# Image filter, text encoder, windowed attention fusion with spiking feed-forward

A Trainium2 kernel in raw Bass, and a series of changes to it. Each change is traced through the code, then its result is given.

The kernel first filters eight images with an iterated flux and divergence scheme while four transformer layers run over the text, and stores the filtered images in `filtered`. It then works through the eight batches in pairs: `prepare` normalises `x`, `fuse_a` runs windowed attention with a sink term and adds the residual into `res`, and `fuse_f` runs a squared-ReLU feed-forward whose result goes through `spike_steps`. The tensor engine multiplies and transposes into PSUM, the scalar engine evacuates and applies activations, the vector engine does maxima, moments and residuals, gpsimd computes `rstd`, and the sync queue loads `x` and stores `res`. Each engine runs its own instruction stream, ordered against the others only by counted semaphores such as `f_sq`, `f_z` and `f_out`. Some of these are raised before the work starts so that the first waits on a free buffer can pass, and `chain` orders the vector engine against itself.

## The inputs

The reference program's inputs, by name, type and shape:

~~~text
x: float32 [8, 1, 256, 256]
x_txt: int32 [8, 128]
L0_tok_vector_field: float32 [256, 256, 2]
L0_tok_nabla_w: float32 [2, 1, 3, 3]
L0_tok_div_w: float32 [1, 2, 3, 3]
L0_txt_emb: float32 [8000, 256]
L0_txt_Wq: float32 [4, 256, 256]
L0_txt_Wk: float32 [4, 256, 256]
L0_txt_Wv: float32 [4, 256, 256]
L0_txt_Wc: float32 [4, 256, 256]
L0_txt_W1: float32 [4, 256, 1024]
L0_txt_b1: float32 [4, 1024]
L0_txt_W2: float32 [4, 1024, 256]
L0_txt_b2: float32 [4, 256]
L0_txt_g1: float32 [4, 256]
L0_txt_be1: float32 [4, 256]
L0_txt_g2: float32 [4, 256]
L0_txt_be2: float32 [4, 256]
L0_attn_sink_bias: float32 []
L0_attn_Wq: float32 [256, 256]
L0_attn_bq: float32 [256]
L0_attn_Wk: float32 [64, 256]
L0_attn_bk: float32 [64]
L0_attn_Wv: float32 [64, 256]
L0_attn_bv: float32 [64]
L0_attn_Wo: float32 [256, 256]
L0_attn_bo: float32 [256]
L0_ffn_W_fc: float32 [1024, 256]
L0_ffn_W_proj: float32 [256, 1024]
~~~

## The kernel

This version passes the check below. Parts that the changes do not touch are left out, as marked.

~~~python
from contextlib import ExitStack
import concourse.bass as bass
from concourse import mybir
F32 = mybir.dt.float32
BF16 = mybir.dt.bfloat16
I32 = mybir.dt.int32
U32 = mybir.dt.uint32
ALU = mybir.AluOpType
ACT = mybir.ActivationFunctionType
AX = mybir.AxisListType
P = 128
B, IMG = 8, 256
D, KC = 256, 2
SEQ = 128
VOCAB = 8000
LAYERS, TH, TKD, M = 4, 16, 16, 1024
MC = M // P
TOK = IMG + SEQ
TT = TOK // P
WIN, FH, FKV, HD = 64, 8, 2, 32
EPS = 1e-5
ITERS = 10
PAIRS = B // 2
RPP = IMG // 64
SLOTS = 2 * ITERS
HALF = 8
MASKED = -65536.0
STEPS = 5
SCALE_T = float(TKD) ** -0.5
SCALE_F = float(HD) ** -0.5
ORDER = [("A", 0), ("A", 1), ("F", 0), ("A", 2), ("F", 1), ("A", 3), ("F", 2), ("F", 3)]
SLOTS_IN = {"A": 3, "F": 2}
def build(nc, d, out):
    with ExitStack() as ctx:
        def sb(name, shape, dt=F32):
            return ctx.enter_context(nc.sbuf_tensor(name, shape, dt))
        def ps(name, shape, dt=F32):
            return ctx.enter_context(nc.psum_tensor(name, shape, dt))
        def sem(name):
            return ctx.enter_context(nc.semaphore(name))
        filtered = nc.dram_tensor("filtered", (2, B, IMG, IMG), F32, kind="Internal").ap()
# ... lines 42 to 128 left out
        def ringed(t):
            return t[:, 0:4 * (IMG + 2)].rearrange("p (r c) -> p r c", r=4)
# ... lines 131 to 149 left out
        names = [
# ... lines 151 to 159 left out
            "f_h_ps", "f_relu", "f_sq", "f_z_ps", "f_z", "f_out", "f_stat", "f_rstd", "f_eps",
            "chain",
            "gen_vf_in", "gen_free", "gen_o_in", "gen_tanh", "gen_u_done", "gen_halo_u", "gen_flux", "gen_halo_p", "gen_div",
            "gen_out", "gen_st", "gen_zero",
# ... lines 164 to 168 left out
        def _(sp):
# ... lines 170 to 173 left out
            for img in range(2):
                for comp in range(2):
                    sp.dma_start(vf[64 * img:64 * img + 64, comp], d["vf"][comp].rearrange("(p r) c -> p r c", r=RPP)).then_inc(s["l_img"], 16)
            for pair in range(PAIRS):
                sp.dma_start(o_all[:, pair], d["o"][2 * pair:2 * pair + 2].rearrange("b (p r) c -> (b p) r c", r=RPP)).then_inc(s["l_img"], 16)
            sp.dma_start(w_attn[:], d["w_attn"][0]).then_inc(s["l_attn"], 16)
# ... lines 180 to 189 left out
            with sp.If(which > 0):
                for k in range(2):
                    sp.dma_start(gen_vf[k], d["vf"][k].rearrange("(p r) c -> p r c", r=2)).then_inc(s["gen_vf_in"], 16)
                def ring_rows(t, done):
                    sp.dma_start(t[1:P, 0], t[0:P - 1, 2]).then_inc(done, 16)
                    sp.dma_start(t[0:P - 1, 3], t[1:P, 1]).then_inc(done, 16)
# ... lines 196 to 206 left out
                sp.wait_ge(s["gen_st"], 16 * B)
            def store_pair(l):
                sp.wait_ge(s["act_img"], l + 1)
                dst = filtered[0].rearrange("(a b) (p r) c -> a (b p) r c", b=2, r=RPP)
                dst = dst[l] if isinstance(l, int) else dst[bass.ds(l, 1)].rearrange("a p r c -> p (a r) c")
                sp.dma_start(dst, f_out[:]).then_inc(s["st_img"], 16)
            with sp.Fori(0, LAYERS - 1) as l:
                sp.wait_ge(s["pe_wc"], 4 * l + 4)
                sp.dma_start(w_attn[:], d["w_attn"][bass.ds(l + 1, 1)].rearrange("a p c n -> p (a c) n")).then_inc(s["l_attn"], 16)
                sp.wait_ge(s["pe_ff1"], 16 * l + 16)
                sp.dma_start(w1[:], d["w1"][bass.ds(l + 1, 1)].rearrange("a p c n -> p (a c) n")).then_inc(s["l_w1"], 16)
                sp.wait_ge(s["pe_ff2"], 4 * l + 4)
                sp.dma_start(w2[:], d["w2"][bass.ds(l + 1, 1)].rearrange("a p c n -> p (a c) n")).then_inc(s["l_w2"], 16)
                sp.wait_ge(s["h_ready"], 4 * l + 8)
                sp.dma_start(vecs[:], d["vecs"][bass.ds(l + 1, 1)].partition_broadcast(P).rearrange("p a v n -> p (a v) n")).then_inc(s["l_vec"], 16)
                sp.wait_ge(s["act_ff1"], 16 * l + 16)
                sp.dma_start(b1[:], d["b1"][bass.ds(l + 1, 1)].rearrange("a p m -> p (a m)")).then_inc(s["l_bc"], 16)
                store_pair(l)
            store_pair(LAYERS - 1)
            sp.wait_ge(s["st_img"], 16 * PAIRS + 16)
            out_v = out.rearrange("b (t p) n -> b p t n", p=P)
            def load_x(b, j):
                src = filtered[bass.ds(which, 1), bass.ds(b, 1)].rearrange("w b (t p) c -> p (w b t) c", p=P)
                sp.dma_start(x[:, j, 0:2], src).then_inc(l_x[j], 16)
            def store(b, j):
                sp.wait_ge(s["f_out"], b + 3)
                sp.dma_start(out_v[bass.ds(b, 1)].rearrange("b p t n -> p (b t) n"), res[:, j]).then_inc(s["st_out"], 16)
            for j in range(2):
                load_x(j, j)
            with sp.Fori(0, B // 2 - 1) as g:
                for j in range(2):
                    sp.wait_ge(s["f_y"], 2 * g + j + 2)
                    load_x(2 * g + 2 + j, j)
                for j in range(2):
                    store(2 * g + j, j)
            for j in range(2):
                store(B - 2 + j, j)
            sp.wait_ge(s["st_out"], 16 * B + 16)
        @block.gpsimd
        def _(pool):
            c = 0
            def const(ins):
                nonlocal c
                ins.then_inc(s["c_pool"], 1)
                c += 1
                pool.wait_ge(s["c_pool"], c)
# ... lines 253 to 265 left out
            for first in range(2):
                for half in range(2):
                    m = mask[64 * half:64 * half + 64, first]
                    const(pool.affine_select(out=m, in_=m, compare_op=ALU.is_gt, fill=MASKED, base=0, pattern=[[0, 4], [1, P]], channel_multiplier=-1))
                    const(pool.affine_select(out=m, in_=m, compare_op=ALU.is_ge, fill=MASKED, base=WIN, pattern=[[0, 4], [-1, P]], channel_multiplier=1))
                    if first and half == 0:
                        const(pool.affine_select(out=m, in_=m, compare_op=ALU.is_ge, fill=MASKED, base=-WIN, pattern=[[0, 4], [1, P]], channel_multiplier=0))
            const(pool.memset(v_f[:, :, :, HD:], 1.0))
            const(pool.memset(v[:], 0.0))
            const(pool.memset(ones_pad[:], 0.0))
            for o in range(2):
                const(pool.memset(ones_pad[:, o, TKD * o:TKD * o + TKD], 1.0))
            for t in (xnT[:, :, 0:WIN], kT_f[:, :, 0:WIN], p0[:, :, 0:1]):
                const(pool.memset(t, 0.0))
            const(pool.memset(u[:, :, IMG:], -1.0))
            pool.wait_ge(s["c_idx"], 1)
            for b in range(B):
                pool.indirect_dma_start(h[:, b, :], None, d["emb"], bass.IndirectOffsetOnAxis(ap=tok_idx[:, b:b + 1], axis=0)).then_inc(s["g_emb"], 16)
            with pool.Fori(0, 2 * LAYERS * PAIRS) as n:
                pool.wait_ge(s["dve_stat"], n + 1)
                pool.tensor_tensor(var_eps[:, 0:2], mv[:, 0:2, 1], eps_c[:, 0:2], ALU.add).then_inc(s["pool_eps"], 1)
                pool.wait_ge(s["pool_eps"], n + 1)
                pool.tensor_tensor(rstd[:, 0:2], var_eps[:, 0:2], pow_half[:, 0:2], ALU.pow).then_inc(s["pool_rstd"], 1)
            with pool.Fori(0, 2 * B) as n:
                pool.wait_ge(s["f_stat"], n + 1)
                pool.tensor_tensor(var_eps[:], mv[:, :, 1], eps_c[:, 0:TT], ALU.add).then_inc(s["f_eps"], 1)
                pool.wait_ge(s["f_eps"], n + 1)
                pool.tensor_tensor(rstd[:], var_eps[:], pow_half[:, 0:TT], ALU.pow).then_inc(s["f_rstd"], 1)
        N_CONST = 13 + 9 + 5 + 3 + 1
        @block.tensor
        def _(pe_):
            mm, tr = pe_.matmul, pe_.transpose
            def filter_slot(l, k):
                if k % 2 == 0:
                    pe_.wait_ge(s["act_tanh"], ITERS * l + k // 2 + 1)
                    mm(halo[:, 0], up_shift[:], u[:, 0, 0:IMG], start=True, stop=False)
                    mm(halo[:, 0], edge[:], ones[0:1, 0:IMG], start=False, stop=True).then_inc(s["pe_halo"], 1)
                else:
                    pe_.wait_ge(s["dve_flux"], ITERS * l + k // 2 + 1)
                    mm(halo[:, 1], down_shift[:], p1[:, RPP - 1], start=True, stop=True).then_inc(s["pe_halo"], 1)
            def turn_h(l, place, bank):
                what, i = ORDER[place]
                pe_.wait_ge(s["h_ready"] if what == "A" else s["dve_ln1"], 4 * l + i + 1)
                for t in range(2):
                    for c in range(KC):
                        last = tr(bank[:, D * c + P * t:D * c + P * t + P], h[:, 2 * i + t, P * c:P * c + P], ident[:])
                last.then_inc(s["pe_hT"], 1)
            def scores(l, i, n):
                t, g = n // 2, n % 2
                if n == 0:
                    pe_.wait_ge(s["act_q"], 4 * l + i + 1)
                if n == 1:
                    pe_.wait_ge(s["act_v"], 4 * l + i + 1)
                if n < 2:
                    pe_.wait_ge(s["act_k"], 8 * l + 2 * i + g + 1)
                for half in range(2):
                    last = mm(ps_s[g][:, 4 * half:4 * half + 4].rearrange("p h k -> p (h k)"), qT[:, g, P * t:P * t + P],
                              km[:, g, t, 4 * half:4 * half + 4].rearrange("p h k -> p (h k)"), start=True, stop=True)
                last.then_inc(s["pe_s"], 1)
            def turn_probs(l, i, n, done):
                pe_.wait_ge(s["act_exp"], 16 * l + 4 * i + n + 1)
                if n == 0:
                    pe_.wait_ge(s["dve_ff2"], 4 * l + done + 1)
                    pe_.wait_ge(s["dve_wc"], 4 * l + i + 1)
                for hh in range(HALF):
                    last = tr(t_heads[:, hh], prob[:, n % 2, hh], ident[:])
                last.then_inc(s["pe_pT"], 1)
            def attend(l, i, n):
                t, g = n // 2, n % 2
                pe_.wait_ge(s["act_pT"], 16 * l + 4 * i + n + 1)
                for den in range(2):
                    for o in range(2):
                        for j in range(4):
                            hh = 2 * j + o
                            w = ones_pad[:, o] if den else v[:, t, HALF * g + hh]
                            last = mm(sums[t][32 * j:32 * j + 32, D * den + P * g:D * den + P * g + P], w, probT[:, hh],
                                      start=(o == 0), stop=(o == 1), skip_group_check=True)
                if g == 1:
                    last.then_inc(s["pe_o"], 1)
            def project(dst, w, m):
                for c in range(KC):
                    last = mm(dst, w_attn[:, c, D * w + P * m:D * w + P * m + P], hT[:, c], start=(c == 0), stop=(c == KC - 1))
                return last
            def ff1(l, i, ms):
                for m in ms:
                    for c in range(KC):
                        last = mm(quad[(m // 2 + 1) % 4][:, D * (m % 2):D * (m % 2) + D], w1[:, c, P * m:P * m + P], hT[:, c], start=(c == 0), stop=(c == KC - 1))
                    if m % 2:
                        last.then_inc(s["pe_ff1"], 1)
            def head(l, place):
                what, i = ORDER[place]
                pe_.wait_ge(s["act_hT"], 8 * l + place + 1)
                if what == "A":
                    if i == 0:
                        pe_.wait_ge(s["l_attn"], 16 * l + 16)
                    project(quad[2][:, 0:D], 1, 0).then_inc(s["pe_k"], 1)
                    project(quad[1][:, 0:D], 0, 0)
                    project(quad[1][:, D:2 * D], 0, 1).then_inc(s["pe_q"], 1)
                else:
                    if i == 0:
                        pe_.wait_ge(s["l_w1"], 16 * l + 16)
                    ff1(l, i, range(4))
            def part_a(l, i, place, done, slot, after_f):
                if place == 0 or after_f:
                    head(l, place)
                if after_f:
                    filter_slot(l, slot)
                project(quad[3][:, 0:D], 1, 1).then_inc(s["pe_k"], 1)
                for t in range(2):
                    for c in range(KC):
# ... lines 376 to 445 left out
            def tile_turn(n, t):
                pe_.wait_ge(s["f_exp"], TT * n + t + 1)
                if t == 0:
                    pe_.wait_ge(s["f_v"], n + 1)
                for hh in range(FH):
                    last = tr(t_heads[:, hh], prob[:, t % 2, hh], ident[:])
                last.then_inc(s["f_pT_ps"], 1)
            def tile_attend(n, t):
                pe_.wait_ge(s["f_pT"], TT * n + t + 1)
                if t:
                    pe_.wait_ge(s["f_attn"], TT * n + t)
                for hh in range(FH):
                    for half in range(2):
                        last = mm(ps_m[WIN * half:WIN * half + WIN, 33 * hh:33 * hh + 33], probT[:, hh, WIN * half:WIN * half + WIN],
                                  v_f[:, 2 * t + half, hh // 4], start=True, stop=True)
                last.then_inc(s["f_o"], 1)
            def fuse_a(n, j):
                pe_.wait_ge(s["f_xn"], n + 1)
                for c in range(KC):
                    bank = ps_m if c == 0 else halo_flat
                    for t in range(TT):
                        last = tr(bank[:, P * t:P * t + P], xn[:, t, P * c:P * c + P], ident[:])
                last.then_inc(s["f_xnT_ps"], 1)
                pe_.wait_ge(s["f_xnT"], n + 1)
                for m in range(KC):
                    for c in range(KC):
                        last = mm(quad[m][:, 0:TOK], wq_f[:, c, P * m:P * m + P], xnT[:, c, WIN:], start=(c == 0), stop=(c == KC - 1))
                last.then_inc(s["f_q_ps"], 1)
                for m in range(FKV):
                    for c in range(KC):
                        last = mm(quad[2 + m][:, 0:TOK], wk_f[:, c, m], xnT[:, c, WIN:], start=(c == 0), stop=(c == KC - 1))
                last.then_inc(s["f_k_ps"], 1)
                pe_.wait_ge(s["f_z"], n - j + 1)
                pe_.wait_ge(s["f_y"], n + 1)
                for w in range(2 * TT):
                    for c in range(KC):
                        last = mm(ps_t[:, 0, 64 * w:64 * w + 64], xnT[:, c, WIN * w:WIN * w + P], wv_f[:, c], start=(c == 0), stop=(c == KC - 1))
                last.then_inc(s["f_v_ps"], 1)
                pe_.wait_ge(s["f_q"], n + 1)
                pe_.wait_ge(s["f_k"], n + 1)
                tile_scores(n, 0)
                tile_scores(n, 1)
                tile_turn(n, 0)
                tile_scores(n, 2)
                tile_attend(n, 0)
                tile_turn(n, 1)
                tile_attend(n, 1)
                tile_turn(n, 2)
                tile_attend(n, 2)
                pe_.wait_ge(s["f_attn"], TT * n + TT)
                for c in range(KC):
                    bank = ps_m if c == 0 else halo_flat
                    for t in range(TT):
                        last = tr(bank[:, P * t:P * t + P], attn_f[:, t, P * c:P * c + P], ident[:])
                last.then_inc(s["f_oT_ps"], 1)
                pe_.wait_ge(s["f_oT"], n + 1)
                for t in range(TT):
                    for c in range(KC):
                        last = mm(t_flat[:, D * t:D * t + D], attnT_f[:, c, P * t:P * t + P], wo_f[:, c], start=(c == 0), stop=(c == KC - 1))
                last.then_inc(s["f_y_ps"], 1)
            def fuse_f(n, j):
                pe_.wait_ge(s["f_xn2"], n + 1)
                for c in range(KC):
                    bank = ps_m if c == 0 else halo_flat
                    for t in range(TT):
                        last = tr(bank[:, P * t:P * t + P], xn2[:, j, t, P * c:P * c + P], ident[:])
                last.then_inc(s["f_xn2T_ps"], 1)
                pe_.wait_ge(s["f_xn2T"], n + 1)
                for m in range(MC):
                    if m >= 4:
                        pe_.wait_ge(s["f_relu"], MC * n + m - 3)
                    for c in range(KC):
                        last = mm(quad[m % 4][:, 0:TOK], w_fc[:, c, P * m:P * m + P], xn2T[:, c], start=(c == 0), stop=(c == KC - 1))
                    last.then_inc(s["f_h_ps"], 1)
                pe_.wait_ge(s["f_y"], n + 3 - j)
                for t in range(TT):
                    for m in range(MC):
                        if t == 0:
                            pe_.wait_ge(s["f_sq"], MC * n + m + 1)
                        if t == 0 and m == 0 and j == 1:
                            pe_.wait_ge(s["f_z"], n + 1)
                        last = mm(t_flat[:, D * t:D * t + D], hid_f[:, m, P * t:P * t + P], w_pr[:, m], start=(m == 0), stop=(m == MC - 1))
                last.then_inc(s["f_z_ps"], 1)
# ... lines 529 to 535 left out
        def _(act):
            A = act.activation
            pending = []
            def flush():
                while pending:
                    pending.pop(0)()
            def filter_slot(l, k):
                if k % 2 == 0:
                    return
                def later():
                    act.wait_ge(s["dve_div"], ITERS * l + k // 2 + 1)
                    if k < SLOTS - 1:
                        A(u[:, :, 0:IMG], fa, ACT.Tanh).then_inc(s["act_tanh"], 1)
                    else:
                        act.wait_ge(s["st_img"], 16 * l + 16)
                        A(f_out[:], fa, ACT.Copy, scale=2.0).then_inc(s["act_img"], 1)
                pending.append(later)
            def exps(l, i, n):
                act.wait_ge(s["dve_max"], 16 * l + 4 * i + n + 1)
                for hh in range(HALF):
                    last = A(prob[:, n % 2, hh], ps_s[n % 2][:, hh], ACT.Exp, bias=neg_max[:, n % 2, hh:hh + 1])
                last.then_inc(s["act_exp"], 1)
            def probs_out(l, i, n):
                act.wait_ge(s["pe_pT"], 16 * l + 4 * i + n + 1)
                A(probT[:].rearrange("p h k -> p (h k)"), t_flat, ACT.Copy).then_inc(s["act_pT"], 1)
            def h_out(l, place, bank):
                act.wait_ge(s["pe_hT"], 8 * l + place + 1)
                A(hT[:].rearrange("p c n -> p (c n)"), bank, ACT.Copy).then_inc(s["act_hT"], 1)
            def keys_out(l, i, g):
                act.wait_ge(s["pe_k"], 8 * l + 2 * i + g + 1)
                for hh in range(HALF):
                    last = A(km[:, g, :, hh], quad[2 + g][:, 0:D].rearrange("p (t k) -> p t k", t=2), ACT.Copy, scale=head_mask[:, hh:hh + 1])
                last.then_inc(s["act_k"], 1)
            def part_a(l, i, place, slot):
                n = 4 * l + i + 1
                keys_out(l, i, 0)
                act.wait_ge(s["pe_q"], n)
                A(qT[:].rearrange("p c n -> p (c n)"), quad[1], ACT.Copy, scale=SCALE_T).then_inc(s["act_q"], 1)
                flush()
                act.wait_ge(s["pe_v"], n)
# ... lines 576 to 613 left out
            with act.If(act.value_load(general[0:1, 0:1], min_val=0, max_val=1) > 0):
                own = gen_u[:, 1:3, 1:IMG + 1]
                def sigmoid(src, count):
                    act.wait_ge(s["gen_u_done"], count)
                    A(own, src, ACT.Tanh).then_inc(s["gen_tanh"], 1)
                    act.wait_ge(s["gen_tanh"], count)
                    A(own, own, ACT.Copy, scale=0.5, bias=0.5).then_inc(s["gen_u_done"], 1)
# ... lines 621 to 631 left out
            act.wait_ge(s["c_scaled"], 3)
            with act.Fori(0, LAYERS) as l:
                A(u[:, :, 0:IMG], o_all[:, bass.ds(l, 1)].rearrange("p a r c -> p (a r) c"), ACT.Tanh).then_inc(s["act_tanh"], 1)
                h_out(l, 0, ps_m[:])
                slot = 0
# ... lines 637 to 640 left out
            def tile_exps(n, t):
                act.wait_ge(s["f_max"], TT * n + t + 1)
                for hh in range(FH):
                    last = A(prob[:, t % 2, hh], ps_s[t % 2][:, hh], ACT.Exp, bias=neg_max[:, t, hh:hh + 1])
                last.then_inc(s["f_exp"], 1)
                A(sink_e[:, t], neg_max[:, t], ACT.Exp, bias=sink[:]).then_inc(s["f_sink"], 1)
            def tile_probs(n, t):
                act.wait_ge(s["f_pT_ps"], TT * n + t + 1)
                A(probT[:].rearrange("p h k -> p (h k)"), t_flat, ACT.Copy).then_inc(s["f_pT"], 1)
            def halves(dst, n_sem, n, done):
                act.wait_ge(n_sem, n + 1)
                A(dst[0], ps_m[:, 0:TOK], ACT.Copy)
                A(dst[1], halo_flat[:, 0:TOK], ACT.Copy).then_inc(done, 1)
            def fuse_a(n, j):
                halves([xnT[:, c, WIN:] for c in range(KC)], s["f_xnT_ps"], n, s["f_xnT"])
                act.wait_ge(s["f_q_ps"], n + 1)
                for m in range(KC):
                    for r in range(4):
                        last = A(qz[:, r, m], quad[m][:, 0:TOK], ACT.Identity, scale=row_mask[:, r:r + 1], bias=bq_m[:, m, r:r + 1])
                last.then_inc(s["f_q"], 1)
                act.wait_ge(s["f_k_ps"], n + 1)
                for m in range(FKV):
                    last = A(kT_f[:, m, WIN:], quad[2 + m][:, 0:TOK], ACT.Identity, bias=bk_f[:, m:m + 1])
                last.then_inc(s["f_k"], 1)
                tile_exps(n, 0)
                tile_exps(n, 1)
                tile_probs(n, 0)
                tile_probs(n, 1)
                tile_exps(n, 2)
                tile_probs(n, 2)
                halves([attnT_f[:, c] for c in range(KC)], s["f_oT_ps"], n, s["f_oT"])
            def fuse_f(n, j):
                halves([xn2T[:, c] for c in range(KC)], s["f_xn2T_ps"], n, s["f_xn2T"])
                for m in range(MC + j):
                    if m < MC:
                        act.wait_ge(s["f_h_ps"], MC * n + m + 1)
                        A(hid_f[:, m], quad[m % 4][:, 0:TOK], ACT.Relu).then_inc(s["f_relu"], 1)
                    if j and m:
                        act.wait_ge(s["f_relu"], MC * n + m)
                        A(hid_f[:, m - 1], hid_f[:, m - 1], ACT.Square).then_inc(s["f_sq"], 1)
                act.wait_ge(s["f_z_ps"], n + 1)
                act.wait_ge(s["f_out"], n + 1)
                A(y_in[:, j], t_flat[:, 0:TT * D], ACT.Copy).then_inc(s["f_z"], 1)
            with act.Fori(0, B // 2) as g:
                for j in range(2):
                    fuse_a(2 * g + j, j)
                for j in range(2):
                    fuse_f(2 * g + j, j)
        @block.vector
        def _(dve):
            chain = [0]
            def tick(ins):
                chain[0] += 1
                ins.then_inc(s["chain"], 1)
                return chain[0]
            def link(ins):
                dve.wait_ge(s["chain"], tick(ins))
            def restart():
                dve.wait_ge(s["chain"], chain[0])
                dve.sem_clear(s["chain"])
                chain[0] = 0
            tt, ts, stt = dve.tensor_tensor, dve.tensor_scalar, dve.scalar_tensor_tensor
            for free in (s["dve_ff2"], s["dve_wc"], s["f_z"], s["f_y"]):
                dve.sem_inc(free, 1)
            for free in (s["st_img"], s["st_out"]):
                dve.sem_inc(free, 16)
            dve.sem_inc(s["f_out"], 2)
            dve.wait_ge(s["l_tok"], 32)
            link(dve.tensor_copy(tok_f[:], tokens[:]))
            link(ts(tok_f[:], tok_f[:], float(-VOCAB), float(VOCAB - 1), ALU.max, ALU.min))
            link(ts(tok_neg[:], tok_f[:], 0.0, float(VOCAB), ALU.is_lt, ALU.mult))
            tt(tok_idx[:], tok_f[:], tok_neg[:], ALU.add).then_inc(s["c_idx"], 1)
            link(dve.memset(taps_std[:], 0.0))
            for at, val in ((4, -1.0), (7, 1.0), (13, -1.0), (14, 1.0), (19, -1.0), (22, 1.0), (30, -1.0), (31, 1.0)):
                link(dve.memset(taps_std[:, at:at + 1], val))
            dve.wait_ge(s["l_taps"], 32)
            link(tt(taps_diff[:], taps[:], taps_std[:], ALU.not_equal))
            link(dve.tensor_reduce(general_f[:], taps_diff[:], AX.X, ALU.max))
            dve.tensor_copy(general[:], general_f[:]).then_inc(s["c_general"], 1)
            dve.wait_ge(s["c_general"], 1)
            restart()
            with dve.If(dve.value_load(general[0:1, 0:1], min_val=0, max_val=1) > 0):
                def taps9(dst, src, at, more):
                    for k in range(9):
                        view = src[:, k // 3:k // 3 + 2, k % 3:k % 3 + IMG]
                        if k == 0 and not more:
                            link(ts(dst, view, taps[:, at:at + 1], None, ALU.mult))
                        else:
                            link(stt(dst, view, taps[:, at + k:at + k + 1], dst, ALU.mult, ALU.add))
                dve.sem_inc(s["gen_free"], 1)
                dve.sem_inc(s["gen_u_done"], 1)
                for t in (*gen_p, gen_u):
                    last = dve.memset(t, 0.0)
                    tick(last) if t is not gen_u else last.then_inc(s["gen_zero"], 1)
                dve.wait_ge(s["gen_zero"], 1)
                dve.wait_ge(s["gen_vf_in"], 32)
                restart()
                with dve.Fori(0, B) as b:
# ... lines 739 to 741 left out
                    with dve.Fori(0, ITERS) as it:
                        n = ITERS * b + it + 1
                        dve.wait_ge(s["gen_halo_u"], 32 * n)
                        for k in range(2):
                            taps9(gen_g[k], gen_u, 9 * k, False)
                            link(tt(gen_g[k], gen_g[k], gen_vf[k], ALU.mult))
                        link(tt(gen_g[0], gen_g[0], gen_g[1], ALU.add))
                        link(stt(gen_q, gen_g[0], -0.5, gen_q, ALU.mult, ALU.add))
                        link(ts(gen_q, gen_q, 0.0, None, ALU.max))
                        tick(tt(gen_p[0][:, 1:3, 1:IMG + 1], gen_q, gen_vf[0], ALU.mult))
                        tt(gen_p[1][:, 1:3, 1:IMG + 1], gen_q, gen_vf[1], ALU.mult).then_inc(s["gen_flux"], 1)
                        dve.wait_ge(s["gen_halo_p"], 64 * n)
                        taps9(gen_t, gen_p[0], 18, False)
                        taps9(gen_t, gen_p[1], 27, True)
                        tt(gen_w, gen_o, gen_t, ALU.subtract).then_inc(s["gen_div"], 1)
                        restart()
                    dve.wait_ge(s["gen_u_done"], (ITERS + 1) * (b + 1) + 1)
                    ts(gen_w, gen_w, 2.0, None, ALU.mult).then_inc(s["gen_out"], 1)
                    dve.wait_ge(s["gen_st"], 16 * b + 16)
                    dve.sem_inc(s["gen_free"], 1)
            dve.wait_ge(s["l_img"], 16 * 8)
            link(ts(vq[:], vf[:], 0.25, None, ALU.mult))
            dve.wait_ge(s["c_pool"], N_CONST)
            for hh in range(HALF):
                tick(dve.tensor_reduce(head_mask[:, hh:hh + 1], ident[:, TKD * hh:TKD * hh + TKD], AX.X, ALU.add))
            for r in range(4):
                tick(dve.tensor_reduce(row_mask[:, r:r + 1], ident[:, 32 * r:32 * r + 32], AX.X, ALU.add))
            dve.wait_ge(s["chain"], chain[0])
            ts(row_mask[:], row_mask[:], SCALE_F, None, ALU.mult).then_inc(s["c_scaled"], 1)
            dve.wait_ge(s["c_scaled"], 1)
            dve.wait_ge(s["l_fus"], 16 * 11)
            for m in range(KC):
                ts(bq_m[:, m], row_mask[:], bq_f[:, m:m + 1], None, ALU.mult).then_inc(s["c_scaled"], 1)
            dve.wait_ge(s["g_emb"], 16 * B)
            tt(h[:], h[:], pe[:].unsqueeze(1).to_broadcast([P, B, D]), ALU.add).then_inc(s["h_ready"], 4)
            dve.wait_ge(s["h_ready"], 4)
            p0_done = [0]
            def flux(l, k):
                dve.wait_ge(s["pe_halo"], SLOTS * l + k + 1)
                tt(fa[:, 0:RPP - 1], u[:, 1:RPP, 0:IMG], u[:, 0:RPP - 1, 0:IMG], ALU.subtract)
                ta = tick(tt(fa[:, RPP - 1], halo[:, 0], u[:, RPP - 1, 0:IMG], ALU.subtract))
                tb = tick(tt(fb, u[:, :, 1:], u[:, :, 0:IMG], ALU.subtract))
                dve.wait_ge(s["chain"], ta)
                tick(tt(fa, fa, vq[:, 0], ALU.mult))
                dve.wait_ge(s["chain"], tb)
                link(tt(fb, fb, vq[:, 1], ALU.mult))
                link(tt(fa, fa, fb, ALU.add))
                link(stt(q_st, q_st, 0.0, fa, ALU.max, ALU.subtract))
                stt(p1[:], q_st, 0.0, vf[:, 0], ALU.max, ALU.mult).then_inc(s["dve_flux"], 1)
                p0_done[0] = tick(stt(p0[:, :, 1:], q_st, 0.0, vf[:, 1], ALU.max, ALU.mult))
                dve.wait_ge(s["dve_flux"], ITERS * l + k // 2 + 1)
            def divergence(l, k):
                tick(tt(fa[:, 1:RPP], p1[:, 1:RPP], p1[:, 0:RPP - 1], ALU.subtract))
                dve.wait_ge(s["chain"], p0_done[0])
                tick(tt(fb, p0[:, :, 1:], p0[:, :, 0:IMG], ALU.subtract))
                dve.wait_ge(s["pe_halo"], SLOTS * l + k + 1)
                link(tt(fa[:, 0], p1[:, 0], halo[:, 1], ALU.subtract))
                link(tt(fa, fa, fb, ALU.add))
                tt(fa, o_all[:, bass.ds(l, 1)].rearrange("p a r c -> p (a r) c"), fa, ALU.subtract).then_inc(s["dve_div"], 1)
            def filter_slot(l, k):
                if k % 2 == 0:
                    flux(l, k)
                else:
                    divergence(l, k)
            def head_max(l, i, n):
                dve.wait_ge(s["pe_s"], 16 * l + 4 * i + n + 1)
                link(dve.tensor_reduce(rmax[:, n % 2], ps_s[n % 2][:], AX.X, ALU.max))
                ts(neg_max[:, n % 2], rmax[:, n % 2], -1.0, None, ALU.mult).then_inc(s["dve_max"], 1)
            def normalise(l, i, t):
                dve.wait_ge(s["pe_o"], 8 * l + 2 * i + t + 1)
                nums, dens = (sums[t][:, D * k:D * k + D].rearrange("p (c n) -> p c n", c=KC) for k in range(2))
                link(dve.reciprocal(rden[:, t], dens))
                tt(attnT[:, :, P * t:P * t + P], nums, rden[:, t], ALU.mult).then_inc(s["dve_attn"], 1)
            def moments(src, n, done):
                for t in range(n):
                    tick(dve.bn_stats(stats[:, t], src[:, t]))
                dve.wait_ge(s["chain"], chain[0])
                for t in range(n):
                    last = dve.bn_aggr(mv[:, t], stats[:, t])
                    tick(last) if t < n - 1 else last.then_inc(done, 1)
            def text_residual(n, i, ps_in, add, freed):
                hp = h[:, 2 * i:2 * i + 2]
                wide = lambda r: vecs[:, r].unsqueeze(1).to_broadcast([P, 2, D])
                tt(hp, ps_in.rearrange("p (t n) -> p t n", t=2), hp, ALU.add).then_inc(freed, 1)
                dve.wait_ge(freed, n + 1)
                if add is not None:
                    link(tt(hp, hp, wide(add), ALU.add))
                return hp, wide
            def norm_start(l, what, i, order):
# ... lines 831 to 840 left out
                def norm_end():
                    dve.wait_ge(s["dve_stat"], 8 * l + order)
                    dve.wait_ge(s["pool_rstd"], 8 * l + order)
                    for t in range(2):
                        tick(ts(hp[:, t], hp[:, t], mv[:, t, 0:1], rstd[:, t:t + 1], ALU.subtract, ALU.mult))
                    dve.wait_ge(s["chain"], chain[0])
                    gain, bias, done = (0, 1, s["dve_ln1"]) if what == "A" else (3, 4, s["h_ready"])
                    dve.wait_ge(s["l_vec"], 16 * l + 16)
                    link(tt(hp, hp, wide(gain), ALU.mult))
                    tt(hp, hp, wide(bias), ALU.add).then_inc(done, 1)
                return norm_end
            restart()
            with dve.Fori(0, LAYERS) as l:
                link(dve.memset(q_st, 0.0))
                slot = 0
                norm_end = None
# ... lines 857 to 881 left out
                restart()
            def order_of(g, j, which):
                return 4 * g + {("x", 0): 1, ("x", 1): 2, ("res", 0): 3, ("res", 1): 4}[which, j]
            def joined_norm(n, src, dst, count, done):
                moments(src, TT, s["f_stat"])
                dve.wait_ge(s["f_stat"], count)
                dve.wait_ge(s["f_rstd"], count)
                for t in range(TT):
                    last = ts(dst[:, t], src[:, t], mv[:, t, 0:1], rstd[:, t:t + 1], ALU.subtract, ALU.mult)
                    tick(last) if t < TT - 1 else last.then_inc(done, 1)
            def tile_max(n, t):
                dve.wait_ge(s["f_s"], TT * n + t + 1)
                link(dve.tensor_reduce(rmax[:, t % 2], ps_s[t % 2][:], AX.X, ALU.max))
                ts(neg_max[:, t], rmax[:, t % 2], sink[:], -1.0, ALU.max, ALU.mult).then_inc(s["f_max"], 1)
            def tile_normalise(n, t):
                dve.wait_ge(s["f_o"], TT * n + t + 1)
                dve.wait_ge(s["f_sink"], TT * n + t + 1)
                o = ps_m[:, 0:33 * FH].rearrange("p (h k) -> p h k", h=FH)
                link(tt(den[:].unsqueeze(2), o[:, :, HD:], sink_e[:, t].unsqueeze(2), ALU.add))
                link(dve.reciprocal(rden_f[:], den[:]))
                tt(attn_f[:, t].rearrange("p (h k) -> p h k", h=FH), o[:, :, 0:HD], rden_f[:].unsqueeze(2).to_broadcast([P, FH, HD]), ALU.mult).then_inc(s["f_attn"], 1)
            def prepare(g, n, j):
                dve.wait_ge(l_x[j], 16 * g + 16)
                ts(x[:, j, 2], h[:, bass.ds(n, 1)].rearrange("p a n -> p (a n)"), 1.0, None, ALU.mult).then_inc(s["f_xt"], 1)
                dve.wait_ge(s["f_xt"], n + 1)
                joined_norm(n, x[:, j], xn, order_of(g, j, "x"), s["f_xn"])
            def fuse_a(g, n, j):
                dve.wait_ge(s["f_v_ps"], n + 1)
                tt(v_f[:, :, :, 0:HD], ps_t[:, 0, 0:64 * 2 * TT].rearrange("p (w j k) -> p w j k", w=2 * TT, j=FKV),
                   bv_f[:].rearrange("p (j k) -> p j k", j=FKV).unsqueeze(1).to_broadcast([P, 2 * TT, FKV, HD]), ALU.add).then_inc(s["f_v"], 1)
                tile_max(n, 0)
                tile_max(n, 1)
                tile_max(n, 2)
                for t in range(TT):
                    tile_normalise(n, t)
                if j == 0:
                    prepare(g, n + 1, 1)
                dve.wait_ge(s["f_y_ps"], n + 1)
                dve.wait_ge(s["st_out"], 32 * g + 16)
                rj = res[:, j]
                tt(rj, t_flat[:, 0:TT * D].rearrange("p (t n) -> p t n", t=TT), x[:, j], ALU.add).then_inc(s["f_y"], 1)
                dve.wait_ge(s["f_y"], n + 2)
                link(tt(rj, rj, bo_f[:].unsqueeze(1).to_broadcast([P, TT, D]), ALU.add))
                joined_norm(n, rj, xn2[:, j], order_of(g, j, "res"), s["f_xn2"])
            def squares(n):
                for m in range(MC):
                    dve.wait_ge(s["f_relu"], MC * n + m + 1)
                    tt(hid_f[:, m], hid_f[:, m], hid_f[:, m], ALU.mult).then_inc(s["f_sq"], 1)
            def spike_steps(n, j):
                dve.wait_ge(s["f_z"], n + 2)
                dve.wait_ge(s["f_out"], n + 2)
                y = y_in[:, j]
                rj = res[:, j].rearrange("p t n -> p (t n)")
                tick(ts(mem, y, 1.0, None, ALU.mult))
                link(ts(spikes, y, 1.0, None, ALU.is_gt))
                for step in range(1, STEPS):
                    link(stt(mem_t, mem, 0.9, y, ALU.mult, ALU.add))
                    link(stt(mem, mem, 1.0, mem_t, ALU.is_gt, ALU.subtract, reverse1=True))
                    link(stt(spikes, mem, 1.0, spikes, ALU.is_gt, ALU.add))
                stt(rj, spikes, 1.0 / STEPS, rj, ALU.mult, ALU.add).then_inc(s["f_out"], 1)
            def two_batches(g, last):
                for j in range(2):
                    fuse_a(g, 2 * g + j, j)
                squares(2 * g)
                spike_steps(2 * g, 0)
                if not last:
                    prepare(g + 1, 2 * g + 2, 0)
                spike_steps(2 * g + 1, 1)
                restart()
            prepare(0, 0, 0)
            restart()
            with dve.Fori(0, B // 2 - 1) as g:
                two_batches(g, False)
            two_batches(B // 2 - 1, True)
def kernel(**inputs):
    import numpy as np
    import concourse.bacc as _bacc
    from concourse import mybir as _mybir
    from concourse.bass_utils import run_bass_kernel_spmd as _run
    I = {k: np.asarray(v) for k, v in inputs.items()}
    def chunks(w):
        return np.ascontiguousarray(np.swapaxes(w.reshape(*w.shape[:-2], -1, P, w.shape[-1]), -3, -2))
    t = {n: I["L0_txt_" + n] for n in ("Wq", "Wk", "Wv", "Wc", "W1", "b1", "W2", "b2", "g1", "be1", "g2", "be2")}
    a = {n: I["L0_attn_" + n] for n in ("Wq", "bq", "Wk", "bk", "Wv", "bv", "Wo", "bo")}
    pos = np.arange(SEQ, dtype=np.float32)[:, None]
    div = np.exp(np.arange(0, D, 2, dtype=np.float32) * np.float32(-np.log(np.float32(10000.0)) / np.float32(D)))
    pe = np.zeros((SEQ, D), np.float32)
    pe[:, 0::2], pe[:, 1::2] = np.sin(pos * div), np.cos(pos * div)
    wk4 = np.stack([np.concatenate([a["Wk"][HD * j:HD * j + HD]] * 4, 0) for j in range(FKV)], 0).reshape(FKV * P, D).T
    arrays = {
        "o": I["x"].reshape(B, IMG, IMG),
        "tokens": I["x_txt"].T,
        "vf": np.transpose(I["L0_tok_vector_field"], (2, 0, 1))[::-1],
        "nabla_w": I["L0_tok_nabla_w"].reshape(18),
        "div_w": I["L0_tok_div_w"].reshape(18),
# ... lines 977 to 981 left out
        "vecs": np.stack([t["g1"], t["be1"], t["b2"], t["g2"], t["be2"]], 1),
        "b1": np.transpose(t["b1"].reshape(LAYERS, MC, P), (0, 2, 1)),
        "wq_f": chunks(a["Wq"].T),
        "wk_f": chunks(wk4).reshape(P, KC, FKV, P),
# ... lines 986 to 990 left out
        "bk_f": np.tile(a["bk"].reshape(FKV, HD), (1, 4)).T,
# ... lines 992 to 997 left out
    for name, arr in arrays.items():
        arr = np.ascontiguousarray(arr)
        feeds["in_" + name] = arr
        d[name] = nc.dram_tensor("in_" + name, arr.shape, _mybir.dt.from_np(arr.dtype), kind="ExternalInput").ap()
    out = nc.dram_tensor("out", (B, TOK, D), F32, kind="ExternalOutput").ap()
# ... lines 1003 to 1006 left out
~~~

## The check

Each version is built for the chip and then run in the instruction-level simulator with its race detector on. The run must end, and the outputs must be finite and agree with the reference within bounds. A version can fail by a data race (a PSUM bank conflict among them), a semaphore race, a deadlock, NaN or inf, wrong values, a read of memory that it has not written, or a refusal by the build. The simulator fills memory that was never written with NaN and refuses most reads of bytes that still belong to an earlier tile.

## Change 1, to the kernel above

~~~diff
--- before.py
+++ after.py
@@ -671,13 +671,9 @@
                 halves([attnT_f[:, c] for c in range(KC)], s["f_oT_ps"], n, s["f_oT"])
             def fuse_f(n, j):
                 halves([xn2T[:, c] for c in range(KC)], s["f_xn2T_ps"], n, s["f_xn2T"])
-                for m in range(MC + j):
-                    if m < MC:
-                        act.wait_ge(s["f_h_ps"], MC * n + m + 1)
-                        A(hid_f[:, m], quad[m % 4][:, 0:TOK], ACT.Relu).then_inc(s["f_relu"], 1)
-                    if j and m:
-                        act.wait_ge(s["f_relu"], MC * n + m)
-                        A(hid_f[:, m - 1], hid_f[:, m - 1], ACT.Square).then_inc(s["f_sq"], 1)
+                for m in range(MC):
+                    act.wait_ge(s["f_h_ps"], MC * n + m + 1)
+                    A(hid_f[:, m], quad[m % 4][:, 0:TOK], ACT.Relu).then_inc(s["f_relu"], 1)
                 act.wait_ge(s["f_z_ps"], n + 1)
                 act.wait_ge(s["f_out"], n + 1)
                 A(y_in[:, j], t_flat[:, 0:TT * D], ACT.Copy).then_inc(s["f_z"], 1)
@@ -942,11 +938,12 @@
             def two_batches(g, last):
                 for j in range(2):
                     fuse_a(g, 2 * g + j, j)
-                squares(2 * g)
-                spike_steps(2 * g, 0)
+                for j in range(2):
+                    squares(2 * g + j)
                 if not last:
                     prepare(g + 1, 2 * g + 2, 0)
-                spike_steps(2 * g + 1, 1)
+                for j in range(2):
+                    spike_steps(2 * g + j, j)
                 restart()
             prepare(0, 0, 0)
             restart()
~~~

The squaring of the odd batch's `hid_f` moves from the scalar engine to `squares` on the vector engine, and both `squares` calls now precede `prepare` and both `spike_steps`. Two things are to be checked: whether the waits on `f_z`, `f_out` and `f_sq` can all be met in this order, and whether `hid_f`, `y_in` and `res` are each overwritten only after their last reader.

`f_z` starts at 1 and `f_out` at 2. In pair g, `squares(2 * g)` needs only `f_relu` and lifts `f_sq` to 16g+8, so the tensor engine completes the even batch. The scalar engine's `act.wait_ge(s["f_out"], n + 1)` asks for 2g+1, then 2g+2, and the 2g earlier spike steps already give 2g+2. It copies the even `y_in`, runs the odd Relus, and `squares(2 * g + 1)` lifts `f_sq` to 16g+16. `f_z` then reaches 2g+3, the most `spike_steps` awaits. `prepare` needs a load issued ahead of this pair's stores, and `f_rstd`, which gpsimd raises once `prepare` itself has raised `f_stat`. Every wait can be met.

A Relu overwrites `hid_f` only after the previous batch's `act.wait_ge(s["f_z_ps"], n + 1)`. The Trainium skill's TensorE page says matmuls complete in program order, so that count covers all 24 projection matmuls. `y_in[:, 0]` is rewritten for batch 2g+2 at `f_out` 2g+3, the increment of its reader `spike_steps(2 * g, 0)`; slot 1 waits for 2g+4. `res` is rewritten behind `st_out` at 32g+16, the initial 16 plus 2g landed stores.

Verdict: it passes the check.

Result: the version passed the check.

## Change 2, on top of change 1

~~~diff
--- before.py
+++ after.py
@@ -938,12 +938,11 @@
             def two_batches(g, last):
                 for j in range(2):
                     fuse_a(g, 2 * g + j, j)
-                for j in range(2):
-                    squares(2 * g + j)
+                squares(2 * g)
+                spike_steps(2 * g, 0)
                 if not last:
                     prepare(g + 1, 2 * g + 2, 0)
-                for j in range(2):
-                    spike_steps(2 * g + j, j)
+                spike_steps(2 * g + 1, 1)
                 restart()
             prepare(0, 0, 0)
             restart()
~~~

The vector engine's `two_batches` now issues `squares(2 * g)`, `spike_steps(2 * g, 0)`, the conditional `prepare` and `spike_steps(2 * g + 1, 1)`, in place of the loops over `j`. Two things are to be checked: whether `prepare` finds `x[:, 0]` and `xn` free at its place between the spike steps, and whether `f_sq` reaches every count that the tensor engine's `fuse_f` waits for.

`fuse_a` reads `x[:, 0]` last in the add that raises `f_y`, and the sync queue reloads that slot behind `sp.wait_ge(s["f_y"], 2 * g + j + 2)`. `prepare` for batch 2 awaits `l_x[0]` at 32. The tensor engine's transposes of `xn` for batch 1 precede its `f_y_ps` increment to 2, which the vector engine's `fuse_a` has already awaited. Both buffers are free at that place.

In the version it starts from, the scalar engine's `fuse_f` applies only Relu to `hid_f`, so `f_sq` is raised by `squares` alone, eight times a call. Each trip now makes one call, for the even batch. In the first trip `f_sq` stops at 8, while the tensor engine's `fuse_f(1, 1)` asks for `MC * n + m + 1`, which is 9.

So `f_z_ps` stays at 1, and the scalar engine waits for 2 before copying `y_in[:, 1]`. `f_z` stays at 2, and `spike_steps(1, 1)` waits for 3. The next `squares` call lies behind that wait, in the following trip. The circle is closed.

Verdict: it deadlocks.

Result: the version deadlocked.

~~~text
DeadlockException: Deadlock detected!
simulate(): machine quiescent with 7 timeline(s) still parked — deadlock:
  Core 0: ACT waits for PE, PE waits for DVE, DVE waits for ACT.
  The program has branches, so an instruction said to be still to come may never run.
  Core 0: ACT is stuck at I-2570 (EventSemaphore, just before kernel.py:679): f_z_ps (Sem175) is 1 and must be >= 2. PE I-1747 (Matmult, kernel.py:527) adds 1 on each pass of its loop, and PE is stuck in that loop at I-1788; 1 more instruction would add to it.
  Core 0: PE is stuck at I-1788 (EventSemaphore, just before kernel.py:527): f_sq (Sem174) is 8 and must be >= 9. DVE I-3636 (TensorTensor, kernel.py:925) adds 1 on each pass of its loop, and DVE is stuck in that loop at I-3727; 15 more instructions would add to it.
[cut]
~~~

## Change 3, to the kernel above

~~~diff
--- before.py
+++ after.py
@@ -704,7 +704,6 @@
                 dve.sem_inc(free, 1)
             for free in (s["st_img"], s["st_out"]):
                 dve.sem_inc(free, 16)
-            dve.sem_inc(s["f_out"], 2)
             dve.wait_ge(s["l_tok"], 32)
             link(dve.tensor_copy(tok_f[:], tokens[:]))
             link(ts(tok_f[:], tok_f[:], float(-VOCAB), float(VOCAB - 1), ALU.max, ALU.min))
@@ -775,7 +774,6 @@
             dve.wait_ge(s["g_emb"], 16 * B)
             tt(h[:], h[:], pe[:].unsqueeze(1).to_broadcast([P, B, D]), ALU.add).then_inc(s["h_ready"], 4)
             dve.wait_ge(s["h_ready"], 4)
-            p0_done = [0]
             def flux(l, k):
                 dve.wait_ge(s["pe_halo"], SLOTS * l + k + 1)
                 tt(fa[:, 0:RPP - 1], u[:, 1:RPP, 0:IMG], u[:, 0:RPP - 1, 0:IMG], ALU.subtract)
@@ -788,15 +786,14 @@
                 link(tt(fa, fa, fb, ALU.add))
                 link(stt(q_st, q_st, 0.0, fa, ALU.max, ALU.subtract))
                 stt(p1[:], q_st, 0.0, vf[:, 0], ALU.max, ALU.mult).then_inc(s["dve_flux"], 1)
-                p0_done[0] = tick(stt(p0[:, :, 1:], q_st, 0.0, vf[:, 1], ALU.max, ALU.mult))
+                link(stt(p0[:, :, 1:], q_st, 0.0, vf[:, 1], ALU.max, ALU.mult))
+            def divergence(l, k):
                 dve.wait_ge(s["dve_flux"], ITERS * l + k // 2 + 1)
-            def divergence(l, k):
+                dve.wait_ge(s["pe_halo"], SLOTS * l + k + 1)
                 tick(tt(fa[:, 1:RPP], p1[:, 1:RPP], p1[:, 0:RPP - 1], ALU.subtract))
-                dve.wait_ge(s["chain"], p0_done[0])
-                tick(tt(fb, p0[:, :, 1:], p0[:, :, 0:IMG], ALU.subtract))
-                dve.wait_ge(s["pe_halo"], SLOTS * l + k + 1)
                 link(tt(fa[:, 0], p1[:, 0], halo[:, 1], ALU.subtract))
-                link(tt(fa, fa, fb, ALU.add))
+                link(tt(fa, fa, p0[:, :, 1:], ALU.add))
+                link(tt(fa, fa, p0[:, :, 0:IMG], ALU.subtract))
                 tt(fa, o_all[:, bass.ds(l, 1)].rearrange("p a r c -> p (a r) c"), fa, ALU.subtract).then_inc(s["dve_div"], 1)
             def filter_slot(l, k):
                 if k % 2 == 0:
~~~

The initial increment of `f_out` by 2 is removed, and `divergence` adds and subtracts the two views of `p0` directly in `fa` instead of forming their difference in `fb`. Two things are to be checked: whether each step on `fa` in `divergence` sees finished `p1`, `p0` and `halo` values, and whether every wait on `f_out` can be met from its new starting count.

`flux` writes `p1` with an increment of `dve_flux` and now writes `p0` under `link`, which waits for completion. `divergence` waits on `dve_flux` for `p1` and on `pe_halo` for `halo[:, 1]` before it touches `fa`. The write of `fa[:, 1:RPP]` ticks `chain`, and the `link` on `fa[:, 0]` waits for a count that includes that tick. The two `p0` steps are linked in turn. The VectorE page of the Trainium skill says program order does not protect a same-engine read after write; here every such read has a wait, and the sum is the same up to rounding.

`f_out` now starts at 0, and its one increment is the last instruction of `spike_steps`. For batch 0 the tensor engine raises `f_z_ps` to 1, and the scalar engine then meets `act.wait_ge(s["f_out"], n + 1)`: 1 against 0. Its copy into `y_in[:, 0]` is held, so `f_z` stays at its initial 1. The vector engine stands in `spike_steps(0, 0)` at `dve.wait_ge(s["f_z"], n + 2)`, 2 against 1, ahead of the increment that the scalar engine needs. Neither can move.

Verdict: it deadlocks.

Result: the version deadlocked.

~~~text
DeadlockException: Deadlock detected!
simulate(): machine quiescent with 42 timeline(s) still parked — deadlock:
  core 0 I-1756: parked on DeviceAcquire { device: Engine { engine: PE, component: WAIT_STAGE }, role: OTHER, parts: DeviceParts { mask: 65535, mode: 0 } }
  core 0 I-1756: parked on SemWait { wait: SyncWait { sync_type: semaphore, id: 171, ant_name: Some("f_xn2T"), wait_mode: sem_ge_reg, wait_value: None, wait_reg: Some("PE_tmp_1475") }, receive_overhead_ns: 29 }
  core 0 I-1757: parked on DeviceAcquire { device: Engine { engine: PE, component: WAIT_STAGE }, role: OTHER, parts: DeviceParts { mask: 65535, mode: 0 } }
  core 0 I-1758: parked on DeviceAcquire { device: Engine { engine: PE, component: WAIT_STAGE }, role: OTHER, parts: DeviceParts { mask: 65535, mode: 0 } }
[cut]
~~~
